# Input-row prefetch depth made a parameter and raised to three steps, with the residual combine placed earlier in the vector step

A Trainium2 kernel in raw Bass, reviewed for correctness before it was run.

## The reference

~~~python
import numpy as np
import jax
import jax.numpy as jnp
def _softmax(x, axis=-1):
    return jax.nn.softmax(x, axis=axis)
def _gelu(x):
    return jax.nn.gelu(x, approximate=True)
def _silu(x):
    return jax.nn.silu(x)
def _sigmoid(x):
    return jax.nn.sigmoid(x)
def _layernorm(x, axis=-1, eps=1e-5):
    m = jnp.mean(x, axis=axis, keepdims=True)
    v = jnp.var(x, axis=axis, keepdims=True)
    return (x - m) / jnp.sqrt(v + eps)
def _scatter_add(tgt, idx, src, axis=0):
    return tgt.at[idx].add(src)
def _segment_sum(src, seg, n):
    return jax.ops.segment_sum(src, seg, n)
kernel_name = 'mk_conv_preact_d1_conv_nchw32_f48b06'
def setup_inputs(seed: int = 0):
    np.random.seed(seed)
    _w = jnp.asarray
    def _rec_inputs():
        import jax
        import jax.numpy as jnp
        _gk = jax.random.key(seed)
        x = -9.26e-05 + 0.9999 * jax.random.normal(jax.random.fold_in(_gk, 1), (8, 32, 384, 384), jnp.float32)
        return x
    x = _rec_inputs()
    def _L0_conv_setup():
        import jax, jax.numpy as jnp
        import numpy as np
        B, C, H, W = (8, 32, 384, 384)
        PLANES, K, P, D, OFFSET = (32, 3, 1, 1, 1)
        def conv2d(x, w, b, pad, dil=1):
            out = jax.lax.conv_general_dilated(x, w, window_strides=(1, 1), padding=[(pad, pad), (pad, pad)], rhs_dilation=(dil, dil), dimension_numbers=('NCHW', 'OIHW', 'NCHW'))
            return out + b[None, :, None, None]
        def reflect(t, rng):
            two = 2.0 * rng
            m = jnp.mod(jnp.abs(t), two)
            r = jnp.where(m > rng, two - m, m)
            return jnp.clip(r, 0.0, rng)
        key = jax.random.key(seed)
        k1, k2, k3 = jax.random.split(key, 3)
        x = jax.random.normal(k1, (B, C, H, W), dtype=jnp.float32)
        koff = 2 * OFFSET + 1
        w_off = jax.random.normal(k2, (2 * C, C, koff, koff), dtype=jnp.float32) * (1.0 / np.sqrt(C * koff * koff))
        b_off = jnp.zeros((2 * C,), dtype=jnp.float32)
        w_dcn = jax.random.normal(k3, (PLANES, C, K, K), dtype=jnp.float32) * (1.0 / np.sqrt(C * K * K))
        b_dcn = jnp.zeros((PLANES,), dtype=jnp.float32)
        return {'x': x, 'w_off': w_off, 'b_off': b_off, 'w_dcn': w_dcn, 'b_dcn': b_dcn}
    _L0_conv_all = _L0_conv_setup()
    _L0_conv_in = {k: v for k, v in _L0_conv_all.items() if k in ('w_off', 'b_off', 'w_dcn', 'b_dcn', )}
    del _L0_conv_all
    return {
        "x": x,
        "L0_conv_w_off": _L0_conv_in["w_off"],
        "L0_conv_b_off": _L0_conv_in["b_off"],
        "L0_conv_w_dcn": _L0_conv_in["w_dcn"],
        "L0_conv_b_dcn": _L0_conv_in["b_dcn"],
    }
def reference(x, L0_conv_w_off, L0_conv_b_off, L0_conv_w_dcn, L0_conv_b_dcn):
    import jax
    import jax.numpy as jnp
    def _L0_conv_ref(x, w_off, b_off, w_dcn, b_dcn):
        import jax, jax.numpy as jnp
        import numpy as np
        B, C, H, W = (8, 32, 384, 384)
        PLANES, K, P, D, OFFSET = (32, 3, 1, 1, 1)
        def conv2d(x, w, b, pad, dil=1):
            out = jax.lax.conv_general_dilated(x, w, window_strides=(1, 1), padding=[(pad, pad), (pad, pad)], rhs_dilation=(dil, dil), dimension_numbers=('NCHW', 'OIHW', 'NCHW'))
            return out + b[None, :, None, None]
        def reflect(t, rng):
            two = 2.0 * rng
            m = jnp.mod(jnp.abs(t), two)
            r = jnp.where(m > rng, two - m, m)
            return jnp.clip(r, 0.0, rng)
        b, c, h, w = x.shape
        n = b * c
        off = (jax.nn.sigmoid(conv2d(x, w_off, b_off, OFFSET * D, D)) - 0.5) * (2.0 * OFFSET)
        off = off.reshape(n, 2, h, w)
        offx = off[:, 0] / (w - 1)
        offy = off[:, 1] / (h - 1)
        gy_base = jnp.arange(h, dtype=jnp.float32) / (h - 1) * 2.0 - 1.0
        gx_base = jnp.arange(w, dtype=jnp.float32) / (w - 1) * 2.0 - 1.0
        gx = gx_base[None, None, :] - offx
        gy = gy_base[None, :, None] - offy
        ix = reflect((gx + 1.0) * 0.5 * (w - 1), float(w - 1))
        iy = reflect((gy + 1.0) * 0.5 * (h - 1), float(h - 1))
        ix0 = jnp.floor(ix)
        iy0 = jnp.floor(iy)
        wx = ix - ix0
        wy = iy - iy0
        i0 = jnp.clip(ix0, 0, w - 1).astype(jnp.int32)
        i1 = jnp.clip(ix0 + 1, 0, w - 1).astype(jnp.int32)
        j0 = jnp.clip(iy0, 0, h - 1).astype(jnp.int32)
        j1 = jnp.clip(iy0 + 1, 0, h - 1).astype(jnp.int32)
        planes = x.reshape(n, h, w)
        nidx = jnp.arange(n)[:, None, None]
        v00 = planes[nidx, j0, i0]
        v01 = planes[nidx, j0, i1]
        v10 = planes[nidx, j1, i0]
        v11 = planes[nidx, j1, i1]
        sampled = v00 * (1 - wy) * (1 - wx) + v01 * (1 - wy) * wx + v10 * wy * (1 - wx) + v11 * wy * wx
        out = sampled.reshape(b, c, h, w)
        return conv2d(out, w_dcn, b_dcn, P, D)
    def _gn(v, G=16, eps=1e-5):
        B_, C_, H_, W_ = v.shape
        g = v.reshape(B_, G, C_ // G, H_, W_)
        m = jnp.mean(g, axis=(2, 3, 4), keepdims=True)
        s = jnp.var(g, axis=(2, 3, 4), keepdims=True)
        return ((g - m) / jnp.sqrt(s + eps)).reshape(v.shape)
    def _ln_c(v, eps=1e-6):
        m = jnp.mean(v, axis=1, keepdims=True)
        s = jnp.var(v, axis=1, keepdims=True)
        return (v - m) / jnp.sqrt(s + eps)
    def _ln_t(v, eps=1e-5):
        m = jnp.mean(v, axis=-1, keepdims=True)
        s = jnp.var(v, axis=-1, keepdims=True)
        return (v - m) / jnp.sqrt(s + eps)
    def _to_tokens(v):
        B_, C_, H_, W_ = v.shape
        return v.reshape(B_, C_, H_ * W_).transpose(0, 2, 1)
    def _from_tokens(t, like):
        B_, C_, H_, W_ = like.shape
        return t.transpose(0, 2, 1).reshape(B_, C_, H_, W_)
    x = x + _L0_conv_ref(_gn(x), L0_conv_w_off, L0_conv_b_off, L0_conv_w_dcn, L0_conv_b_dcn)
    return x
_drawn_inputs = setup_inputs
def setup_inputs(seed=0):
    import zlib
    import numpy as np
    out = dict(_drawn_inputs(seed))
    spreads = {'L0_conv_b_off': (0.0, 0.268), 'L0_conv_b_dcn': (0.0, 0.1)}
    factors = {}
    for name, (base, spread) in spreads.items():
        noise = np.random.default_rng([zlib.crc32(name.encode()), seed]).standard_normal(out[name].shape)
        drawn = base * np.exp(spread * noise) if base else spread * noise
        out[name] = jnp.asarray(drawn.astype(out[name].dtype))
    for name, factor in factors.items():
        out[name] = (out[name] * factor).astype(out[name].dtype)
    return out
~~~

## The kernel before

This version passed the check below.

~~~python
from contextlib import ExitStack
import concourse.bass as bass
from concourse import mybir
B, C, H, W = 8, 32, 384, 384
KW = 3
GROUP = 2
EPS = 1e-5
QR = 4
P = QR * C
G = 2
SR = G * QR
STEPS = H // SR
U = 6
ITERS = STEPS // U
WP = W + 2
HALF = P // 2
NX, NN, NT, NU, NO = 6, 3, 2, 3, 2
LAG = 3
CREDIT = 6
BANDS = P // C
SPAN = H * W // BANDS
CHUNKS = (ITERS - 2) * U
CH = SPAN // CHUNKS
NS = 2
assert CHUNKS * CH == SPAN and STEPS % U == 0 and CHUNKS % NS == 0
OX, OY, OUTC = 0, 1, 2
CONSTS = 2 * KW + QR + 2
INNER, TOP, BOTTOM = 0, 1, 2
def conv_kernel(nc, x, w_all, bias_all, avg_src, avg_dst, out):
    f32 = mybir.dt.float32
    u32 = mybir.dt.uint32
    ALU = mybir.AluOpType
    ACT = mybir.ActivationFunctionType
    def image(t, b):
        return t[bass.ds(b, 1), :, :, :].rearrange("b c h w -> (b c) h w")
    def own_rows(t, b, row0):
        return image(t, b)[:, bass.ds(row0, G, QR), :]
    def image_rows(b, row0, n):
        return image(x, b)[:, bass.ds(row0, n), :]
    def windows(b, row0):
        v = image(x, b)[:, bass.ds(row0 - 1, G, QR), :]
        return bass.AP(tensor=v.tensor, offset=v.offset, ap=[*v.ap[:-1], [1, 3 * W]])
    def chunks(b, q):
        v = x[bass.ds(b, 1), :, :, :].rearrange("b c (q r) w -> (b c q) (r w)", q=BANDS)
        return v[:, bass.ds(q * CH, CH)]
    ctx = ExitStack()
    with ctx:
        def sb(name, shape, dt=f32):
            return ctx.enter_context(nc.sbuf_tensor(name, shape, dt))
        def ps(name, shape):
            return ctx.enter_context(nc.psum_tensor(name, shape, f32))
        def sem(name):
            return ctx.enter_context(nc.semaphore(name))
        x_in = sb("x_in", [P, NX, G, 3, W])
        CENTRE, UP, MID, DOWN = 0, 1, 2, 3
        norm = sb("norm", [P, NN, 4, G, WP])
        near = sb("near", [P, NT, 3, G, WP])
        shift = sb("shift", [P, NT, 2, G, WP])
        pick = sb("pick", [P, NT, 2, G, WP])
        samp = sb("samp", [P, NU, G, WP])
        samp_up = sb("samp_up", [P, NU, G, WP])
        samp_dn = sb("samp_dn", [P, NU, G, WP])
        res = sb("res", [P, NO, G, W])
        stat_in = sb("stat_in", [P, NS, CH])
        stat_out = sb("stat_out", [P, CH])
        chunk_sum = sb("chunk_sum", [P, NS])
        neg_mean = sb("neg_mean", [P, CHUNKS])
        sq_dev = sb("sq_dev", [P, CHUNKS])
        bn_mean = sb("bn_mean", [P, 6])
        agg = sb("agg", [P, 3])
        mv = sb("mv", [P, 2])
        dev = sb("dev", [P, 4])
        gvar = sb("gvar", [P, 1])
        coef_next = sb("coef_next", [P, 2])
        minus_half = sb("minus_half", [P, 1])
        coef = sb("coef", [P, 2])
        wt = sb("wt", [P, 3, 3, KW, HALF])
        bias = sb("bias", [P, 3])
        a_src = sb("a_src", [P, P])
        a_dst = sb("a_dst", [P, P])
        p_off = [ps(f"p_off{k}", [P, G, 512]) for k in range(2)]
        p_out = ps("p_out", [P, G, 512])
        p_stat = ps("p_stat", [P, 512])
        consts_in = sem("consts_in")
        zeroed = sem("zeroed")
        weights_seq = sem("weights_seq")
        var_ready = sem("var_ready")
        root_done = sem("root_done")
        weights_ready = sem("weights_ready")
        pads_ready = sem("pads_ready")
        rows_in = [sem("rows_in_even"), sem("rows_in_odd")]
        top_in = sem("top_in")
        bottom_in = sem("bottom_in")
        moved = [sem(f"moved_{k}") for k in range(NU)]
        dn_last = [sem(f"dn_last_{k}") for k in range(NU)]
        stored = [sem("stored_even"), sem("stored_odd")]
        stat_got = [sem("stat_got_0"), sem("stat_got_1")]
        sum_done = sem("sum_done")
        mean_done = sem("mean_done")
        stat_seq = sem("stat_seq")
        agg_seq = sem("agg_seq")
        stat_agg = sem("stat_agg")
        mean_mm = sem("mean_mm")
        dev_seq = sem("dev_seq")
        group_mm = sem("group_mm")
        coef_ready = sem("coef_ready")
        coef_set = sem("coef_set")
        norm_done = sem("norm_done")
        near_pre = sem("near_pre")
        off_mm = [sem("xoff_mm"), sem("yoff_mm")]
        tanh_done = [sem("xtanh_done"), sem("ytanh_done")]
        size_done = [sem("xsize_done"), sem("ysize_done")]
        pick_done = [sem("xpick_done"), sem("ypick_done")]
        v_near = sem("v_near")
        v_centre = sem("v_centre")
        v_corner = sem("v_corner")
        v_xdiff = sem("v_xdiff")
        v_xprod = sem("v_xprod")
        v_xlerp = sem("v_xlerp")
        v_ydiff = sem("v_ydiff")
        v_yprod = sem("v_yprod")
        samp_done = sem("samp_done")
        out_mm = sem("out_mm")
        out_done = sem("out_done")
        held = {"sp": sem("sp_held"), "dve": sem("dve_held")}
        def hold(eng, name, semaphore, value):
            eng.wait_ge(semaphore, value)
            eng.sem_inc(held[name], 1)
        block = ctx.enter_context(nc.Block())
        def flat(planes):
            return planes.rearrange("p k g w -> p k (g w)")
        ROWS_IN, EDGE_IN, MOVED, LAST, STORED = QR * 16, 2 * 16, 5 * 16, 16, QR * 16
        def uses(b, i, u, ring):
            return b * (STEPS // ring) + i * (U // ring) + u // ring + 1
        def images(eng, step):
            def one(b, fresh):
                for u in range(U):
                    step(b, 0, u, u, fresh)
                with eng.Fori(1, ITERS - 1) as i:
                    for u in range(U):
                        step(b, i, u, None, False)
                for u in range(U):
                    step(b, ITERS - 1, u, STEPS - U + u, False)
            one(0, True)
            with eng.Fori(1, B) as b:
                one(b, False)
        @block.sync
        def _(sp):
            sp.wait_ge(zeroed, 4)
            for ro in range(2):
                for ky in range(KW):
                    kr = ro + ky
                    sp.dma_start(
                        wt[kr * C:(kr + 1) * C, INNER, :, :, ro * C:(ro + 1) * C].rearrange("k u d m -> k (u d) m"),
                        w_all[ky].rearrange("u d k m -> k (u d) m")).then_inc(consts_in, 16)
            for r in range(QR):
                sp.dma_start(bias[r * C:(r + 1) * C, :], bias_all).then_inc(consts_in, 16)
            sp.dma_start(a_src[:, :], avg_src).then_inc(consts_in, 16)
            sp.dma_start(a_dst[:, :], avg_dst).then_inc(consts_in, 16)
            def load(b, row0, slot, first, last):
                landed = rows_in[slot % 2]
                for r in range(QR):
                    dst = x_in[r * C:(r + 1) * C, slot]
                    if first and r == 0:
                        sp.dma_start(dst[:, 1], image_rows(b, QR - 1, 3)).then_inc(landed, 16)
                        sp.dma_start(dst[:, 0, 1:3], image_rows(b, 0, 2)).then_inc(top_in, 16)
                        sp.dma_start(dst[:, 0, 0:1], image_rows(b, 1, 1)).then_inc(top_in, 16)
                    elif last and r == QR - 1:
                        sp.dma_start(dst[:, 0], image_rows(b, H - QR - 2, 3)).then_inc(landed, 16)
                        sp.dma_start(dst[:, 1, 0:2], image_rows(b, H - 2, 2)).then_inc(bottom_in, 16)
                        sp.dma_start(dst[:, 1, 2:3], image_rows(b, H - 2, 1)).then_inc(bottom_in, 16)
                    else:
                        sp.dma_start(dst.rearrange("c g k w -> c g (k w)"), windows(b, row0 + r)).then_inc(landed, 16)
            def stat_load(b, q, slot):
                sp.dma_start(stat_in[:, slot, :], chunks(b, q)).then_inc(stat_got[slot], 16)
            for q in range(CHUNKS):
                if q >= NS:
                    sp.wait_ge(stat_seq, q - NS + 1)
                stat_load(0, q, q % NS)
            load(0, 0, 0, True, False)
            load(0, SR, 1, False, False)
            def step(b, i, u, s, fresh):
                m = i * U + u
                n = b * STEPS + m
                nxt = (b + 1) % B
                if s is None:
                    q = (i - 1) * U + u
                    hold(sp, "sp", stat_seq, (b + 1) * CHUNKS + q - NS + 1)
                    stat_load(nxt, q, u % NS)
                hold(sp, "sp", out_done, n - NX + 3 + CREDIT)
                hold(sp, "sp", norm_done, n + 1)
                edge = s is not None and s >= STEPS - 2
                bb, row = (nxt, (s + 2 - STEPS) * SR) if edge else (b, (m + 2) * SR)
                load(bb, row, (u + 2) % NX, edge and row == 0, s == STEPS - 3)
                hold(sp, "sp", samp_done, n + 1 + CREDIT)
                hold(sp, "sp", out_mm, n - LAG + 1 + CREDIT)
                a, z = u % NU, (u - 1) % NU
                sp.dma_start(samp_up[C:P, a], samp[0:P - C, a]).then_inc(moved[a], 16)
                sp.dma_start(samp_up[0:C, a, 1:G], samp[P - C:P, a, 0:G - 1]).then_inc(moved[a], 16)
                above = samp[P - C:P, a, G - 1] if s == 0 else samp[P - C:P, z, G - 1]
                if s == 0:
                    above = samp[0:C, a, 0]
                sp.dma_start(samp_up[0:C, a, 0], above).then_inc(moved[a], 16)
                sp.dma_start(samp_dn[0:P - C, a], samp[C:P, a]).then_inc(moved[a], 16)
                sp.dma_start(samp_dn[P - C:P, a, 0:G - 1], samp[0:C, a, 1:G]).then_inc(moved[a], 16)
                if s != 0:
                    sp.dma_start(samp_dn[P - C:P, z, G - 1], samp[0:C, a, 0]).then_inc(dn_last[z], 16)
                if s == STEPS - 1:
                    sp.dma_start(samp_dn[P - C:P, a, G - 1], samp[0:C, a, 0]).then_inc(dn_last[a], 16)
                if not (fresh and s < LAG):
                    before = s is not None and s < LAG
                    store(n - LAG, b - 1 if before else b, (STEPS + s - LAG if before else m - LAG) * SR, u - LAG)
            def store(n, b, row0, u):
                hold(sp, "sp", out_done, n + 1 + CREDIT)
                for r in range(QR):
                    sp.dma_start(own_rows(out, b, row0 + r), res[r * C:(r + 1) * C, u % NO]).then_inc(stored[u % NO], 16)
            for k in range(NU):
                sp.sem_inc(moved[k], MOVED)
                sp.sem_inc(dn_last[k], LAST)
            for k in range(NO):
                sp.sem_inc(stored[k], STORED)
            images(sp, step)
            for late in range(LAG):
                s = STEPS - LAG + late
                store((B - 1) * STEPS + s, B - 1, s * SR, s)
            for k in range(2):
                sp.wait_ge(stored[k], (B * STEPS // 2 + 1) * STORED)
                sp.wait_ge(rows_in[k], (B * STEPS // 2 + 1) * ROWS_IN)
        @block.gpsimd
        def _(pool):
            for t in (norm, near, shift):
                nc.gpsimd.memset(t[:], 0.0).then_inc(pads_ready, 1)
            nc.gpsimd.memset(pick[:], 0.0).then_inc(pads_ready, 1)
            pool.wait_ge(pads_ready, 4)
            nc.gpsimd.memset(pick[:, :, 0, :, 1:2], 1.0).then_inc(pads_ready, 1)
            nc.gpsimd.memset(minus_half[:], -0.5).then_inc(pads_ready, 1)
            pool.wait_ge(pads_ready, 6)
            def root(images):
                pool.wait_ge(var_ready, images)
                nc.gpsimd.tensor_tensor(coef_next[:, 0:1], gvar[:, :], minus_half[:, :], ALU.pow).then_inc(root_done, 1)
            root(1)
            with pool.Fori(0, B) as b:
                root(b + 2)
        @block.scalar
        def _(act):
            act.wait_ge(pads_ready, 6)
            act.wait_ge(weights_ready, 2)
            def normalise(b, i, u, s):
                n, a = b * STEPS + i * U + u, u % NN
                act.wait_ge(rows_in[u % 2], uses(b, i, u, 2) * ROWS_IN)
                if s is not None and s % STEPS == 0:
                    act.wait_ge(top_in, (b + 1 + s // STEPS) * EDGE_IN)
                if s == STEPS - 1:
                    act.wait_ge(bottom_in, (b + 1) * EDGE_IN)
                act.wait_ge(samp_done, n - 2 + CREDIT)
                act.wait_ge(off_mm[1], n - 2 + CREDIT)
                nc.scalar.activation(norm[:, a, UP:DOWN + 1, :, 1:W + 1], x_in[:, u % NX].rearrange("p g k w -> p k g w"),
                                     ACT.Identity, bias=coef[:, 1:2], scale=coef[:, 0:1]).then_inc(norm_done, 1)
            def lay_out(n, u):
                a, t = u % NN, u % NT
                act.wait_ge(norm_done, n + 1)
                act.wait_ge(samp_done, n - 1 + CREDIT)
                nc.scalar.activation(flat(near[:, t])[:, :, 1:G * WP],
                                     flat(norm[:, a, UP:DOWN + 1])[:, :, 0:G * WP - 1], ACT.Copy)
                nc.scalar.activation(norm[:, a, CENTRE, :, 1:W + 1], norm[:, a, UP, :, 1:W + 1],
                                     ACT.Copy).then_inc(near_pre, 1)
            act.sem_inc(pick_done[0], CREDIT)
            act.sem_inc(pick_done[1], CREDIT)
            def new_coefficients(images):
                act.wait_ge(coef_ready, images)
                act.wait_ge(norm_done, (images - 1) * STEPS)
                nc.scalar.activation(coef[:, :], coef_next[:, :], ACT.Copy).then_inc(coef_set, 1)
                act.wait_ge(coef_set, images)
            def chunk_stats(images, q, slot, n_got):
                act.wait_ge(stat_got[slot], n_got * 16)
                act.wait_ge(stat_seq, images * CHUNKS + q)
                nc.scalar.activation(stat_out[:, :], stat_in[:, slot, :], ACT.Copy,
                                     accum_out=chunk_sum[:, slot:slot + 1]).then_inc(sum_done, 1)
                act.wait_ge(sum_done, images * CHUNKS + q + 1)
                mean = neg_mean[:, bass.ds(q, 1)]
                nc.scalar.activation(neg_mean[:, bass.ds(q, 1)], chunk_sum[:, slot:slot + 1], ACT.Copy,
                                     scale=-1.0 / CH).then_inc(mean_done, 1)
                act.wait_ge(mean_done, images * CHUNKS + q + 1)
                nc.scalar.activation(stat_out[:, :], stat_in[:, slot, :], ACT.Square, bias=mean,
                                     accum_out=sq_dev[:, bass.ds(q, 1)]).then_inc(stat_seq, 1)
            for q in range(CHUNKS):
                chunk_stats(0, q, q % NS, q // NS + 1)
            act.wait_ge(coef_ready, 1)
            nc.scalar.activation(coef[:, :], coef_next[:, :], ACT.Copy).then_inc(coef_set, 1)
            act.wait_ge(coef_set, 1)
            normalise(0, 0, 0, 0)
            lay_out(0, 0)
            def step(b, i, u, s, fresh):
                m = i * U + u
                n = b * STEPS + m
                t = u % NT
                act.wait_ge(samp_done, n - 1 + CREDIT)
                for k in range(2):
                    lo, hi = (1, W - 1) if k == 0 else (0, W)
                    act.wait_ge(off_mm[k], n + 1 + CREDIT)
                    nc.scalar.activation(shift[:, t, k, :, 1:W + 1], p_off[k][:, :, 0:W], ACT.Tanh,
                                         bias=bias[:, k:k + 1], scale=-0.5).then_inc(tanh_done[k], 1)
                    nc.scalar.activation(pick[:, t, k, :, 1 + lo:1 + hi], p_off[k][:, :, lo:hi], ACT.Relu,
                                         bias=bias[:, k:k + 1], scale=-0.5).then_inc(pick_done[k], 1)
                    act.wait_ge(tanh_done[k], n + 1)
                    nc.scalar.activation(shift[:, t, k, :, 1:W + 1], shift[:, t, k, :, 1:W + 1], ACT.Abs,
                                         scale=0.5).then_inc(size_done[k], 1)
                    if k == 0:
                        if s == STEPS - 1:
                            new_coefficients(b + 2)
                        normalise(b, i, u + 1, None if s is None else s + 1)
                lay_out(n + 1, u + 1)
                if s is None:
                    q = (i - 1) * U + u
                    chunk_stats(b + 1, q, u % NS, (b + 1) * (CHUNKS // NS) + (i - 1) * (U // NS) + u // NS + 1)
            images(act, step)
        @block.tensor
        def _(pe):
            pe.wait_ge(consts_in, 16 * CONSTS)
            pe.sem_inc(off_mm[0], CREDIT)
            pe.sem_inc(off_mm[1], CREDIT)
            pe.sem_inc(out_mm, CREDIT)
            def group_mean():
                nc.tensor.matmul(p_stat[:, 0:1], a_src[:, :], mv[:, 0:1], start=True, stop=True).then_inc(mean_mm, 1)
            def group_both():
                nc.tensor.matmul(p_stat[:, 2:4], a_dst[:, :], dev[:, 2:4], start=True, stop=True).then_inc(group_mm, 1)
            pe.wait_ge(stat_agg, 1)
            pe.wait_ge(agg_seq, 4)
            group_mean()
            pe.wait_ge(dev_seq, 3)
            group_both()
            pe.wait_ge(weights_ready, 2)
            def conv(dst, conv_no, above, below, first, last):
                for g in range(G):
                    for dx in range(KW):
                        for half, src in ((0, above), (1, below)):
                            v = TOP if first and g == 0 and half == 0 else \
                                BOTTOM if last and g == G - 1 and half == 1 else INNER
                            mm = nc.tensor.matmul(dst[half * HALF:(half + 1) * HALF, g, 0:W], wt[:, v, conv_no, dx, :],
                                                  src[:, g, dx:dx + W], start=(dx == 0), stop=(dx == KW - 1))
                return mm
            def offsets(n, u, first, last):
                a = u % NN
                pe.wait_ge(norm_done, n + 1)
                for k in range(2):
                    pe.wait_ge(pick_done[k], n + CREDIT)
                    conv(p_off[k], k, norm[:, a, UP], norm[:, a, DOWN], first, last).then_inc(off_mm[k], 1)
            def output(b, i, u, first, last):
                n, a = b * STEPS + i * U + u, u % NU
                pe.wait_ge(moved[a], (uses(b, i, u, NU) + 1) * MOVED)
                pe.wait_ge(dn_last[a], (uses(b, i, u, NU) + 1) * LAST)
                pe.wait_ge(out_done, n + CREDIT)
                conv(p_out, OUTC, samp_up[:, a], samp_dn[:, a], first, last).then_inc(out_mm, 1)
            def step(b, i, u, s, fresh):
                m = i * U + u
                n = b * STEPS + m
                if s == STEPS - 2:
                    pe.wait_ge(dev_seq, (b + 2) * 3)
                    group_both()
                offsets(n, u, s == 0, s == STEPS - 1)
                if s == STEPS - 3:
                    pe.wait_ge(stat_agg, b + 2)
                    pe.wait_ge(agg_seq, (b + 2) * 4)
                    group_mean()
                if not (fresh and s < LAG):
                    output(b, i, u - LAG, s == LAG, s == LAG - 1)
            images(pe, step)
            for late in range(U - LAG, U):
                output(B - 1, ITERS - 1, late, False, late == U - 1)
        @block.vector
        def _(dve):
            nc.vector.memset(wt[:], 0.0).then_inc(zeroed, 1)
            nc.vector.memset(samp_up[:], 0.0).then_inc(zeroed, 1)
            nc.vector.memset(samp_dn[:], 0.0).then_inc(zeroed, 1)
            nc.vector.memset(samp[:], 0.0).then_inc(zeroed, 1)
            dve.wait_ge(consts_in, 16 * CONSTS)
            nc.vector.tensor_scalar(bias[:, 0:2], bias[:, 0:2], -0.5, None, ALU.mult).then_inc(weights_seq, 1)
            dve.wait_ge(weights_seq, 1)
            nc.vector.tensor_copy(wt[:, TOP], wt[:, INNER]).then_inc(weights_seq, 1)
            nc.vector.tensor_copy(wt[:, BOTTOM], wt[:, INNER]).then_inc(weights_seq, 1)
            dve.wait_ge(weights_seq, 3)
            nc.vector.memset(wt[0:C, TOP], 0.0).then_inc(weights_ready, 1)
            nc.vector.memset(wt[P - C:P, BOTTOM], 0.0).then_inc(weights_ready, 1)
            def partition_stats(images):
                dve.wait_ge(stat_seq, images * CHUNKS)
                nc.vector.bn_stats(bn_mean[:, :], neg_mean[:, :]).then_inc(agg_seq, 1)
                nc.vector.reduce_sum(agg[:, 2:3], sq_dev[:, :], axis=mybir.AxisListType.X).then_inc(agg_seq, 1)
                hold(dve, "dve", agg_seq, images * 4 - 2)
                nc.vector.bn_aggr(agg[:, 0:2], bn_mean[:, :]).then_inc(agg_seq, 1)
                dve.wait_ge(agg_seq, images * 4 - 1)
                nc.vector.tensor_scalar(mv[:, 0:1], agg[:, 0:1], -1.0, None, ALU.mult).then_inc(agg_seq, 1)
                nc.vector.scalar_tensor_tensor(mv[:, 1:2], agg[:, 2:3], 1.0 / SPAN, agg[:, 1:2],
                                               ALU.mult, ALU.add).then_inc(stat_agg, 1)
            def deviation(images):
                dve.wait_ge(stat_agg, images)
                dve.wait_ge(agg_seq, images * 4)
                dve.wait_ge(mean_mm, images)
                nc.vector.tensor_tensor(dev[:, 0:1], mv[:, 0:1], p_stat[:, 0:1], ALU.subtract).then_inc(dev_seq, 1)
                nc.vector.tensor_copy(dev[:, 2:3], mv[:, 0:1]).then_inc(dev_seq, 1)
                dve.wait_ge(dev_seq, images * 3 - 1)
                nc.vector.scalar_tensor_tensor(dev[:, 3:4], dev[:, 0:1], dev[:, 0:1], mv[:, 1:2],
                                               ALU.mult, ALU.add).then_inc(dev_seq, 1)
            def variance(images):
                dve.wait_ge(group_mm, images)
                nc.vector.tensor_scalar(gvar[:, :], p_stat[:, 3:4], EPS, None, ALU.add).then_inc(var_ready, 1)
            def coefficients(images):
                dve.wait_ge(root_done, images)
                nc.vector.scalar_tensor_tensor(coef_next[:, 1:2], p_stat[:, 2:3], -1.0, coef_next[:, 0:1],
                                               ALU.mult, ALU.mult).then_inc(coef_ready, 1)
            partition_stats(1)
            deviation(1)
            variance(1)
            coefficients(1)
            dve.sem_inc(samp_done, CREDIT)
            dve.sem_inc(out_done, CREDIT)
            def result(b, i, u):
                n = b * STEPS + i * U + u
                dve.wait_ge(out_mm, n + 1 + CREDIT)
                dve.wait_ge(stored[u % NO], (uses(b, i, u - 2, NO) + 1) * STORED)
                nc.vector.scalar_tensor_tensor(res[:, u % NO], p_out[:, :, 0:W], bias[:, 2:3], x_in[:, u % NX, :, 1],
                                               ALU.add, ALU.add).then_inc(out_done, 1)
            def sample(b, i, u, fresh):
                n = b * STEPS + i * U + u
                a, t, z = u % NN, u % NT, u % NU
                hold(dve, "dve", near_pre, n + 1)
                hold(dve, "dve", pick_done[0], n + 1 + CREDIT)
                nc.vector.copy_predicated(
                    flat(near[:, t])[:, :, 0:G * WP - 1],
                    flat(pick[:, t, 0:1]).bitcast(u32)[:, :, 0:G * WP - 1].broadcast_to([P, 3, G * WP - 1]),
                    flat(norm[:, a, UP:DOWN + 1])[:, :, 1:G * WP]).then_inc(v_near, 1)
                hold(dve, "dve", pick_done[1], n + 1 + CREDIT)
                nc.vector.copy_predicated(norm[:, a, CENTRE, :, 1:W + 1], pick[:, t, 1, :, 1:W + 1].bitcast(u32),
                                          norm[:, a, DOWN, :, 1:W + 1]).then_inc(v_centre, 1)
                hold(dve, "dve", v_near, n + 1)
                nc.vector.copy_predicated(near[:, t, 0, :, 1:W + 1], pick[:, t, 1, :, 1:W + 1].bitcast(u32),
                                          near[:, t, 2, :, 1:W + 1]).then_inc(v_corner, 1)
                base = norm[:, a, CENTRE:MID + 1:MID - CENTRE, :, :].rearrange("p k g w -> p k (g w)")
                pair = near[:, t, 0:2, :, :].rearrange("p k g w -> p k (g w)")
                tx = shift[:, t, 0:1].rearrange("p k g w -> p k (g w)").broadcast_to([P, 2, G * WP])
                ty = shift[:, t, 1].rearrange("p g w -> p (g w)")
                dve.wait_ge(v_corner, n + 1)
                dve.wait_ge(v_centre, n + 1)
                nc.vector.tensor_tensor(pair, pair, base, ALU.subtract).then_inc(v_xdiff, 1)
                dve.wait_ge(v_xdiff, n + 1)
                dve.wait_ge(size_done[0], n + 1)
                nc.vector.tensor_tensor(pair, tx, pair, ALU.mult).then_inc(v_xprod, 1)
                dve.wait_ge(v_xprod, n + 1)
                nc.vector.tensor_tensor(pair, base, pair, ALU.add).then_inc(v_xlerp, 1)
                chosen, middle = (near[:, t, k].rearrange("p g w -> p (g w)") for k in range(2))
                dve.wait_ge(v_xlerp, n + 1)
                nc.vector.tensor_tensor(chosen, chosen, middle, ALU.subtract).then_inc(v_ydiff, 1)
                if not (fresh and u < LAG):
                    result(b, i, u - LAG)
                dve.wait_ge(v_ydiff, n + 1)
                dve.wait_ge(size_done[1], n + 1)
                nc.vector.tensor_tensor(chosen, ty, chosen, ALU.mult).then_inc(v_yprod, 1)
                dve.wait_ge(v_yprod, n + 1)
                dve.wait_ge(moved[z], (uses(b, i, u - 3, NU) + 1) * MOVED)
                dve.wait_ge(moved[(z + 1) % NU], (uses(b, i, u - 2, NU) + 1) * MOVED)
                dve.wait_ge(dn_last[(z - 1) % NU], (uses(b, i, u - 4, NU) + 1) * LAST)
                nc.vector.tensor_tensor(samp[:, z].rearrange("p g w -> p (g w)"), middle, chosen, ALU.add).then_inc(samp_done, 1)
            def step(b, i, u, s, fresh):
                m = i * U + u
                n = b * STEPS + m
                if s == STEPS - 3:
                    deviation(b + 2)
                if s == STEPS - 2:
                    variance(b + 2)
                sample(b, i, u, fresh)
                if s == STEPS - 2:
                    coefficients(b + 2)
                if s == STEPS - 4:
                    partition_stats(b + 2)
            images(dve, step)
            for late in range(U - LAG, U):
                result(B - 1, ITERS - 1, late)
def kernel(x, L0_conv_w_off, L0_conv_b_off, L0_conv_w_dcn, L0_conv_b_dcn):
    import numpy as np
    import concourse.bacc as bacc
    from concourse.bass_utils import run_bass_kernel_spmd
    x, w_off, b_off, w_dcn, b_dcn = (np.ascontiguousarray(a) for a in (
        x, L0_conv_w_off, L0_conv_b_off, L0_conv_w_dcn, L0_conv_b_dcn))
    w_all = np.stack([w_off[0::2], w_off[1::2], w_dcn])
    w_all = np.ascontiguousarray(w_all.transpose(3, 0, 4, 2, 1))
    bias_all = np.ascontiguousarray(np.stack([b_off[0::2], b_off[1::2], b_dcn], axis=1))
    source = np.arange(P) // BANDS // GROUP
    target = np.arange(P) % C // GROUP
    share = np.float32(1 / (GROUP * BANDS))
    avg_src = np.where(source[:, None] == source[None, :], share, np.float32(0))
    avg_dst = np.where(source[:, None] == target[None, :], share, np.float32(0))
    nc = bacc.Bacc("TRN2", target_bir_lowering=False, num_devices=1)
    arrays = {"x": x, "w_all": w_all, "bias_all": bias_all, "avg_src": avg_src, "avg_dst": avg_dst}
    args = [nc.dram_tensor(f"in_{k}", a.shape, mybir.dt.from_np(a.dtype), kind="ExternalInput").ap()
            for k, a in arrays.items()]
    out = nc.dram_tensor("out", x.shape, mybir.dt.float32, kind="ExternalOutput").ap()
    conv_kernel(nc, *args, out)
    r = run_bass_kernel_spmd(nc, [{f"in_{k}": a for k, a in arrays.items()}], core_ids=[0])
    return r.results[0]["out"]
~~~

## The change

The sync engine should fetch input rows three steps ahead of use instead of two, so that a late load no longer holds up normalisation. A constant `AHEAD` replaces the hard-coded distance in the prologue loads, the slot and row arithmetic, the image wrap-around, the waits that free a slot and the final drain. The vector engine also issues `result` directly after the x-difference. The convolution output is then combined earlier, which releases its `x_in` slot and PSUM sooner and fills the gap before the next dependent operation.

~~~diff
--- before.py
+++ after.py
@@ -13,8 +13,9 @@
 U = 6
 ITERS = STEPS // U
 WP = W + 2
 HALF = P // 2
+AHEAD = 3
 NX, NN, NT, NU, NO = 6, 3, 2, 3, 2
 LAG = 3
 CREDIT = 6
 BANDS = P // C
@@ -176,23 +177,23 @@
             for q in range(CHUNKS):
                 if q >= NS:
                     sp.wait_ge(stat_seq, q - NS + 1)
                 stat_load(0, q, q % NS)
-            load(0, 0, 0, True, False)
-            load(0, SR, 1, False, False)
+            for s in range(AHEAD):
+                load(0, s * SR, s, s == 0, False)
             def step(b, i, u, s, fresh):
                 m = i * U + u
                 n = b * STEPS + m
                 nxt = (b + 1) % B
                 if s is None:
                     q = (i - 1) * U + u
                     hold(sp, "sp", stat_seq, (b + 1) * CHUNKS + q - NS + 1)
                     stat_load(nxt, q, u % NS)
-                hold(sp, "sp", out_done, n - NX + 3 + CREDIT)
-                hold(sp, "sp", norm_done, n + 1)
-                edge = s is not None and s >= STEPS - 2
-                bb, row = (nxt, (s + 2 - STEPS) * SR) if edge else (b, (m + 2) * SR)
-                load(bb, row, (u + 2) % NX, edge and row == 0, s == STEPS - 3)
+                hold(sp, "sp", out_done, n + AHEAD - NX + 1 + CREDIT)
+                hold(sp, "sp", norm_done, n + AHEAD - 1)
+                over = s is not None and s >= STEPS - AHEAD
+                bb, row = (nxt, (s + AHEAD - STEPS) * SR) if over else (b, (m + AHEAD) * SR)
+                load(bb, row, (u + AHEAD) % NX, over and row == 0, s == STEPS - 1 - AHEAD)
                 hold(sp, "sp", samp_done, n + 1 + CREDIT)
                 hold(sp, "sp", out_mm, n - LAG + 1 + CREDIT)
                 a, z = u % NU, (u - 1) % NU
                 sp.dma_start(samp_up[C:P, a], samp[0:P - C, a]).then_inc(moved[a], 16)
@@ -224,9 +225,9 @@
                 s = STEPS - LAG + late
                 store((B - 1) * STEPS + s, B - 1, s * SR, s)
             for k in range(2):
                 sp.wait_ge(stored[k], (B * STEPS // 2 + 1) * STORED)
-                sp.wait_ge(rows_in[k], (B * STEPS // 2 + 1) * ROWS_IN)
+                sp.wait_ge(rows_in[k], (B * STEPS + AHEAD + 1 - k) // 2 * ROWS_IN)
         @block.gpsimd
         def _(pool):
             for t in (norm, near, shift):
                 nc.gpsimd.memset(t[:], 0.0).then_inc(pads_ready, 1)
@@ -440,18 +441,18 @@
                 ty = shift[:, t, 1].rearrange("p g w -> p (g w)")
                 dve.wait_ge(v_corner, n + 1)
                 dve.wait_ge(v_centre, n + 1)
                 nc.vector.tensor_tensor(pair, pair, base, ALU.subtract).then_inc(v_xdiff, 1)
+                if not (fresh and u < LAG):
+                    result(b, i, u - LAG)
                 dve.wait_ge(v_xdiff, n + 1)
                 dve.wait_ge(size_done[0], n + 1)
                 nc.vector.tensor_tensor(pair, tx, pair, ALU.mult).then_inc(v_xprod, 1)
                 dve.wait_ge(v_xprod, n + 1)
                 nc.vector.tensor_tensor(pair, base, pair, ALU.add).then_inc(v_xlerp, 1)
                 chosen, middle = (near[:, t, k].rearrange("p g w -> p (g w)") for k in range(2))
                 dve.wait_ge(v_xlerp, n + 1)
                 nc.vector.tensor_tensor(chosen, chosen, middle, ALU.subtract).then_inc(v_ydiff, 1)
-                if not (fresh and u < LAG):
-                    result(b, i, u - LAG)
                 dve.wait_ge(v_ydiff, n + 1)
                 dve.wait_ge(size_done[1], n + 1)
                 nc.vector.tensor_tensor(chosen, ty, chosen, ALU.mult).then_inc(v_yprod, 1)
                 dve.wait_ge(v_yprod, n + 1)
~~~

## The check

The check is the build for the chip, then a run in the instruction-level simulator with its race detector on. The run must end, and the outputs must be finite and agree with the reference within bounds. The ways it can end:

A. it passes
B. a data race: two accesses to the same memory (SBUF, PSUM or DRAM) that nothing orders, a PSUM bank conflict among them
C. a semaphore race: a wait that different increments can meet, or an increment or clear that is not ordered with a wait and can change what the wait sees
D. deadlock or hang: instructions wait on each other for ever, whether the build finds the cycle, the simulator stops, or the run times out
E. NaN or inf turns up in an output or on the way
F. wrong values: finite, but they differ from the reference by more than the check allows
G. a read of memory that was never written or still holds another tile's data, or an access out of bounds
H. the build refuses the kernel: no space, an operand or instruction that the hardware rules do not allow, or a check of the builder such as low-precision accumulation
I. the chip stops the program with an error

## The review, before the run

**Slot reuse in `x_in`.** Step n loads step n+3 into slot `(u + AHEAD) % NX`, which held step n-3. Its last reader is `result(n-3)`, which brings `out_done` to n-2+CREDIT. The new wait `n + AHEAD - NX + 1 + CREDIT` equals n-2+CREDIT, so it is exact. For n = 0, 1, 2 it asks for 4, 5, 6, which the initial credit of 6 covers. Safe.

**Wrap and edges.** The top load is issued at s = 45 (row 0), then rows 8 and 16 at s = 46 and 47. The bottom load is at s = 44 and fetches row 376, step 47. `row == 0` is evaluated only when `over` is true, where `row` is a plain integer. `top_in` receives 9 × 32, and the last wait is 9 × 32. Safe.

**Drain.** There are 384 + 3 = 387 loads, 194 even and 193 odd. `(B * STEPS + AHEAD + 1 - k) // 2` gives 194 and 193. Safe.

**Deadlock.** SP step n now needs `result(n-3)`, which runs inside DVE `sample(n)`.
- That needs PE `output(n-3)`, whose moves come from SP steps n-3 and n-2, and the store of n-5, issued in SP step n-2.
- It also needs ACT's picks for n, the second of which follows `normalise(n+1)`, loaded at SP step n-2.
- The hold on `norm_done` at n+2 needs that same `normalise(n+1)`.
- At s = 47, `normalise` of the next image needs coefficients from DVE step 46 and rows loaded at SP step 45.

None of these reaches back into SP step n. No cycle.

**Moved `result`.** It touches `res`, `p_out`, `bias` and `x_in`, none of which the x-lerp writes. Its own waits on `out_mm` and `stored` move with it. The waits on `v_xdiff` and `v_ydiff` still precede their consumers. Safe. The arithmetic is unchanged.

**`rows_in` counting.** This deserves the least trust. There are two semaphores, chosen by `landed = rows_in[slot % 2]`, and each load adds 64 through four DMAs. ACT waits for `uses(b, i, u, 2) * ROWS_IN`. That identifies a load only if two loads of the same parity are never outstanding across such a wait.

In the loop `hold(sp, "sp", norm_done, n + AHEAD - 1)` enforces this. Load n+3 shares parity with n+1 and is issued only after `normalise(n+1)` has passed its wait. The hold is stronger than slot reuse requires, so protecting the count is its purpose.

The prologue has no such hold:

`for s in range(AHEAD): load(0, s * SR, s, s == 0, False)`

With AHEAD = 3 it issues steps 0, 1 and 2 back to back. Steps 0 and 2 both use `rows_in[0]`, so eight DMAs worth 128 are outstanding. The first `normalise(0, 0, 0, 0)` waits for `rows_in[0]` ≥ 64.

Any mixture of increments from steps 0 and 2 can reach 64, for example 48 from step 0 and 16 from step 2. Then a band of slot 0 may still be in flight when ACT reads it. The old prologue loaded only steps 0 and 1, of different parity, and loaded step 2 after `norm_done` ≥ 1.

No other edge closes this. ACT's `stat_got`, `coef_ready` and `top_in` waits do not cover all four `rows_in` DMAs of step 0. Issue order on the SP queue does not help: the Trainium skill's page "DMA: Bandwidth & Descriptors" says completion is not FIFO per issuing engine. It also says two in-flight DMAs sharing a semaphore let a wait pass early, so each in-flight slot should have its own.

In a timed run step 0 may well land first and the values come out right. The wait is still ambiguous, which a race detector should report at the first `normalise`. It could instead report the dependent `x_in` read as a data race, or accept the order if it treats one queue as FIFO. From step 1 onward every `rows_in` wait is unambiguous.

Chances: A 0.13, B 0.07, C 0.75, D 0.02, E 0.005, F 0.01, G 0.01, H 0.004, I 0.001.

Forecast: C.

## The result

The version failed with a semaphore race.

~~~text
SemaphoreRace: Activation (I-2738) waits for semaphore $107 rows_in_even >= 64, which can be met by SP (I-135) (incremented it to 16), SP (I-138) (incremented it to 32), SP (I-139) (incremented it to 48), SP (I-140) (incremented it to 64) and also by SP (I-145) (incremented it to 80), SP (I-146) (incremented it to 96), SP (I-147) (incremented it to 112), SP (I-148) (incremented it to 128): on hardware the wait may pass after either.
~~~

## The repair

A later version passed the same check. Against the failing version:

~~~diff
--- before.py
+++ after.py
@@ -89,7 +89,7 @@
         root_done = sem("root_done")
         weights_ready = sem("weights_ready")
         pads_ready = sem("pads_ready")
-        rows_in = [sem("rows_in_even"), sem("rows_in_odd")]
+        rows_in = [sem(f"rows_in_{k}") for k in range(AHEAD)]
         top_in = sem("top_in")
         bottom_in = sem("bottom_in")
         moved = [sem(f"moved_{k}") for k in range(NU)]
@@ -159,7 +159,7 @@
             sp.dma_start(a_src[:, :], avg_src).then_inc(consts_in, 16)
             sp.dma_start(a_dst[:, :], avg_dst).then_inc(consts_in, 16)
             def load(b, row0, slot, first, last):
-                landed = rows_in[slot % 2]
+                landed = rows_in[slot % AHEAD]
                 for r in range(QR):
                     dst = x_in[r * C:(r + 1) * C, slot]
                     if first and r == 0:
@@ -189,7 +189,7 @@
                     hold(sp, "sp", stat_seq, (b + 1) * CHUNKS + q - NS + 1)
                     stat_load(nxt, q, u % NS)
                 hold(sp, "sp", out_done, n + AHEAD - NX + 1 + CREDIT)
-                hold(sp, "sp", norm_done, n + AHEAD - 1)
+                hold(sp, "sp", norm_done, n + 1)
                 over = s is not None and s >= STEPS - AHEAD
                 bb, row = (nxt, (s + AHEAD - STEPS) * SR) if over else (b, (m + AHEAD) * SR)
                 load(bb, row, (u + AHEAD) % NX, over and row == 0, s == STEPS - 1 - AHEAD)
@@ -226,7 +226,8 @@
                 store((B - 1) * STEPS + s, B - 1, s * SR, s)
             for k in range(2):
                 sp.wait_ge(stored[k], (B * STEPS // 2 + 1) * STORED)
-                sp.wait_ge(rows_in[k], (B * STEPS + AHEAD + 1 - k) // 2 * ROWS_IN)
+            for k in range(AHEAD):
+                sp.wait_ge(rows_in[k], (B * STEPS // AHEAD + 1) * ROWS_IN)
         @block.gpsimd
         def _(pool):
             for t in (norm, near, shift):
@@ -248,7 +249,7 @@
             act.wait_ge(weights_ready, 2)
             def normalise(b, i, u, s):
                 n, a = b * STEPS + i * U + u, u % NN
-                act.wait_ge(rows_in[u % 2], uses(b, i, u, 2) * ROWS_IN)
+                act.wait_ge(rows_in[u % AHEAD], uses(b, i, u, AHEAD) * ROWS_IN)
                 if s is not None and s % STEPS == 0:
                     act.wait_ge(top_in, (b + 1 + s // STEPS) * EDGE_IN)
                 if s == STEPS - 1:
~~~

## Which parts matter

Each of these was run through the same check:

- the repair without its part at lines 192 to 192 (from `hold(sp, "sp", norm_done, n + AHEAD - 1)`) of the failing version: passed the check
- only the part of the repair at lines 92 to 92 (from `rows_in = [sem("rows_in_even"), sem("rows_in_odd")]`) of the failing version: failed with a semaphore race ("SemaphoreRace: Activation (I-2738) waits for semaphore $107 rows_in_0 >= 64, which can be met by SP (I-135) (incremented it to 16), SP (I-138) (incremented it to 32), SP (I-139) (incremented it to 48), SP (I-140) (incremented it to 64) and also by SP (I-145) (incremented it to 80), SP (I-146) (incremented it to 96), SP (I-147) (incremented it to 112), SP (I-148) (incremented it to 128): on hardware the wait may pass after either.")
- only the part of the repair at lines 162 to 162 (from `landed = rows_in[slot % 2]`) of the failing version: was refused by the build ("IndexError: list index out of range /   line 497, in kernel: conv_kernel(nc, *args, out) /   line 148, in conv_kernel: @block.sync")
- only the part of the repair at lines 229 to 229 (from `sp.wait_ge(rows_in[k], (B * STEPS + AHEAD + 1 - k) // 2 * ROWS_IN)`) of the failing version: was refused by the build ("IndexError: list index out of range /   line 498, in kernel: conv_kernel(nc, *args, out) /   line 148, in conv_kernel: @block.sync")
- only the part of the repair at lines 251 to 251 (from `act.wait_ge(rows_in[u % 2], uses(b, i, u, 2) * ROWS_IN)`) of the failing version: was refused by the build ("IndexError: list index out of range /   line 145, in images: one(0, True) /   line 139, in one: step(b, 0, u, u, fresh)")
- the repair without its part at lines 92 to 92 (from `rows_in = [sem("rows_in_even"), sem("rows_in_odd")]`) of the failing version: was refused by the build ("IndexError: list index out of range /   line 498, in kernel: conv_kernel(nc, *args, out) /   line 148, in conv_kernel: @block.sync")

## Why

**The fault.** Three lines cause it together: `rows_in = [sem("rows_in_even"), sem("rows_in_odd")]`, `landed = rows_in[slot % 2]`, and the new prologue `for s in range(AHEAD): load(0, s * SR, s, s == 0, False)`. With `AHEAD = 3` the prologue issues the loads of steps 0, 1 and 2 with no wait between them. Steps 0 and 2 are both even, so both add to `rows_in_even`.

The instruction numbers in the message follow from counting `load`.
- Step 0 with `first` set issues one DMA on `landed`, two on `top_in`, then three on `landed`. That gives I-135, I-138, I-139 and I-140, with 136 and 137 on `top_in`, and `rows_in_even` reaches 64.
- Step 1 issues four DMAs on the odd semaphore, which accounts for 141 to 144.
- Step 2 issues I-145 to I-148 on `rows_in_even`, reaching 128.

The waiter is `normalise(0, 0, 0, 0)`. Its wait is `uses(0, 0, 0, 2) * ROWS_IN` = 1 × 64. Eight DMAs of 16 are outstanding and any four of them reach 64, so the wait can pass on increments of step 2 while a band of slot 0 has not landed. The old prologue loaded only steps 0 and 1, one per semaphore, and step 2 was issued after `norm_done` reached 1.

Inside the loop the failing version has `hold(sp, "sp", norm_done, n + AHEAD - 1)`. It delays load n+3 until `normalise(n+1)`, the previous user of that parity, is done. The prologue has no such edge.

**The repair.** It makes `AHEAD` semaphores and selects one with `slot % AHEAD` when loading and `u % AHEAD` when waiting. The three prologue loads now go to three different semaphores. Load n+3 shares its semaphore with load n, and is issued only after `norm_done` has reached at least n+1, which means `normalise(n)` has passed its wait. So each wait has only one load outstanding on its semaphore. This cures the ambiguity and does not merely silence the check. The grouping is consistent because `NX`, `U` and `STEPS` (6, 6 and 48) are all multiples of 3.

**What the runs of parts decide.**
- The list at line 92 alone fails with the same message but for the semaphore's name, now `rows_in_0`, since loads and waits still use modulo 2 and never touch the third semaphore.
- The load line, the drain line or the wait line alone is refused with an IndexError, because the list has only two entries. The repair without line 92 is refused for the same reason.
- The repair without line 192 passes. Relaxing the hold to `norm_done, n + 1` is therefore not part of the cure. It asks for one normalisation less, which can let a load start earlier only for n = 0, 1 and 2: from n = 3 on, the `out_done` hold waits for `result(n-3)` in `sample(n)`, which needs ACT's second pick for n, issued after `normalise(n+1)`. The value n+1 is exactly what three semaphores need.

The drain line must follow the new grouping. There are 387 loads, now 129 per semaphore, and the old drain would wait for 194 × 64 on the first one, which never comes (by arithmetic, not run). Lines 92, 162 and 251 together without the drain line were not run.

The moved `result` call, the slot and row arithmetic and the `out_done` hold are unchanged by the repair, which passes with them, so none of them had to be mended for this check.

**Not settled.** The message names one wait. That the loop's later `rows_in` waits were unambiguous in the failing version rests on the hold, not on a run. A smaller cure, such as holding the third prologue load until `norm_done` reaches 1, was not run.

## On a chip

It could do harm: ACT could normalise a part of slot 0 that has not landed and so compute from stale bytes. The Trainium skill's page "DMA: Bandwidth & Descriptors" says that completion is not FIFO per issuing engine, and reports stale reads on trn2 when two DMAs in flight shared one semaphore. How often it would happen in this kernel is not shown.

## The review in hindsight

The review named the fault and its letter. The deciding step was to state what a `rows_in` wait needs, that "two loads of the same parity are never outstanding across such a wait", and then to test it separately in the loop and in the prologue. The loop passes through the `norm_done` hold. The prologue has no hold, and "eight DMAs worth 128 are outstanding" against a wait of 64 is what the message lists, four increments and four more.

It also asked whether another edge or the SP queue's issue order could close the gap, and rejected both. The places it called safe, including slot reuse, the drain count and the moved `result`, are not contradicted by any run.

## What to carry to other kernels

When a prefetch distance grows, check the number of completion semaphores as well as the number of buffer slots: loads in flight together that are waited for one at a time need different semaphores, or a wait can be met by the wrong load. Check the prologue apart from the loop, because a hold inside the loop does not order loads issued before it. When the grouping changes, move the semaphore list, the increment, the wait and the final drain together; changing any one of these four alone was refused or still failed here.
